# A change to a kernel

A Trainium2 kernel in raw Bass. Each change is traced through the code before it is run; then its result is given, and at the end why.

## The reference

~~~python
import numpy as np
import jax
import jax.numpy as jnp
def _softmax(x, axis=-1):
    return jax.nn.softmax(x, axis=axis)
def _gelu(x):
    return jax.nn.gelu(x, approximate=True)
def _silu(x):
    return jax.nn.silu(x)
def _sigmoid(x):
    return jax.nn.sigmoid(x)
def _layernorm(x, axis=-1, eps=1e-05):
    m = jnp.mean(x, axis=axis, keepdims=True)
    v = jnp.var(x, axis=axis, keepdims=True)
    return (x - m) / jnp.sqrt(v + eps)
def _scatter_add(tgt, idx, src, axis=0):
    return tgt.at[idx].add(src)
def _segment_sum(src, seg, n):
    return jax.ops.segment_sum(src, seg, n)
kernel_name = 'mk_adj_resnorm_d1_adj_r2_49085e'
def setup_inputs(seed: int=0):
    np.random.seed(seed)
    _w = jnp.asarray
    def _rec_inputs():
        import jax
        import jax.numpy as jnp
        _gk = jax.random.key(seed)
        x = -0.0006008 + 1.001 * jax.random.normal(jax.random.fold_in(_gk, 1), (8192, 128), jnp.float32)
        _a = jax.random.bernoulli(jax.random.fold_in(_gk, 2), 0.000976562, (8192, 8192))
        _a = jnp.logical_or(_a, jnp.eye(8192, dtype=bool))
        _af = _a.astype(jnp.float32)
        _af = _af * jax.random.uniform(jax.random.fold_in(_gk, 3), (8192, 8192), jnp.float32, 0.05, 1)
        adj = _af
        return (x, adj)
    x, adj = _rec_inputs()
    def _L0_gnn_setup():
        import jax, jax.numpy as jnp
        import numpy as np
        N = 5000
        F = 128
        key = jax.random.key(seed)
        k1, k2 = jax.random.split(key)
        x = jax.random.normal(k1, (N, F), dtype=jnp.float32)
        A = jax.random.uniform(k2, (N, N), dtype=jnp.float32)
        W = jnp.ones((F,), dtype=jnp.float32)
        return {'input': x, 'A': A, 'W': W}
    _L0_gnn_all = _L0_gnn_setup()
    _L0_gnn_in = {k: v for k, v in _L0_gnn_all.items() if k in ('W',)}
    del _L0_gnn_all
    return {'x': x, 'adj': adj, 'L0_gnn_W': _L0_gnn_in['W']}
def reference(x, adj, L0_gnn_W):
    import jax
    import jax.numpy as jnp
    def _L0_gnn_ref(input, A, W):
        import jax, jax.numpy as jnp
        import numpy as np
        N = 5000
        F = 128
        hidden = input * W
        return A @ hidden
    x = _layernorm(x + _L0_gnn_ref(x, adj, L0_gnn_W), axis=-1)
    return x
_drawn_inputs = setup_inputs
def setup_inputs(seed=0):
    import zlib
    import numpy as np
    out = dict(_drawn_inputs(seed))
    spreads = {'L0_gnn_W': (1.0, 0.2)}
    factors = {}
    for name, (base, spread) in spreads.items():
        noise = np.random.default_rng([zlib.crc32(name.encode()), seed]).standard_normal(out[name].shape)
        drawn = base * np.exp(spread * noise) if base else spread * noise
        out[name] = jnp.asarray(drawn.astype(out[name].dtype))
    for name, factor in factors.items():
        out[name] = (out[name] * factor).astype(out[name].dtype)
    return out
~~~

## The kernel

This version passes the check below.

~~~python
from contextlib import ExitStack
import concourse.bass as bass
from concourse import mybir
F32 = mybir.dt.float32
F32R = mybir.dt.float32r
U16 = mybir.dt.uint16
ALU = mybir.AluOpType
ACT = mybir.ActivationFunctionType
P = 128
ROWS = 512
CHUNKS = 4
EPS = 1e-5
LINE = 2048
RAW = 6
HI = 3
LO = 3
XSEMS = 4
OUT = 2
BANKS = 7
FIRST = 6
QUARTERS = 18
HALVED = 30
FINE = 4
LAG = 3
APART = 10
LAP = 3
WARM = (7, 3)
LAST = 2
ON_PE = 1
COPY_AFTER = 2
PLANES_AFTER = 3
DMA_TURN_AFTER = 4 + RAW
JOIN_AFTER = 11
RESIDUAL_AFTER = 12
SOONER = 2
STATS_AFTER = 13
VARIANCE_AFTER = 14
ROOT_AFTER = 16
NORM_AFTER = 17
ROWS_AFTER = 19
STORE_AFTER = 27
def tile_at(t, tpg):
    if t < FIRST * tpg:
        return t % FIRST, t // FIRST
    return t // tpg, t % tpg
def resnorm_program(nc, x, head, adj, w, ident, xT, out):
    _, TPG, F = x.shape
    F //= CHUNKS
    TILES = QUARTERS + adj.shape[0]
    GROUPS = TILES // TPG
    BLOCKS = ROWS // P
    assert F == P and GROUPS == TPG and CHUNKS * F == ROWS
    assert FINE <= FIRST and QUARTERS % RAW == 0 and HALVED % RAW == 0 and FIRST < BANKS
    PACED = QUARTERS + HALVED
    assert LAG < CHUNKS
    assert (GROUPS - 1 - FIRST) % LAP == 0 and LAP * TPG % HI == 0 and LAP * TPG % LO == 0
    assert FIRST * TPG % HI == 0 and FIRST * TPG % LO == 0 and ON_PE == 1 and FIRST >= BANKS - 1
    def last_tile(g):
        return FIRST * (TPG - 1) + g if g < FIRST else (g + 1) * TPG - 1
    def epilogue_from(g):
        if g == 0:
            return last_tile(FIRST - 1)
        return max(last_tile(g), epilogue_from(g - 1) + APART)
    def by_dma(g):
        return g < GROUPS - ON_PE
    def epilogue_of(t, after):
        return [g for g in range(GROUPS - 1) if epilogue_from(g) + after == t]
    def turned_of(t, after):
        return [g for g in range(GROUPS - 1)
                if epilogue_from(g) + after - (SOONER if g == GROUPS - 2 else 0) == t]
    def parts(n):
        return [slice(i * CHUNKS // n, (i + 1) * CHUNKS // n) for i in range(n)]
    def loads(t):
        return parts(CHUNKS if t < QUARTERS else 2 if t < PACED else 1)
    def pieces(t):
        return parts(CHUNKS if t < FINE else 2 if t < PACED else 1)
    def high_pieces(t):
        return parts(CHUNKS if t < PACED else 1)
    def made(t, i=None):
        done = sum(len(pieces(u)) for u in range(min(t, PACED))) + max(t - PACED, 0)
        return done + (len(pieces(t)) if i is None else i + 1)
    def high_made(t, chunks):
        done = sum(len(high_pieces(u)) for u in range(min(t, PACED))) + max(t - PACED, 0)
        return done + (chunks.stop if t < PACED else 1)
    def whole_high_made(t):
        return t + (PACED * (CHUNKS - 1) + 1)
    def whole_made(t):
        return t + (FINE * CHUNKS + (PACED - FINE) * 2 + 1 - PACED)
    def turn_of(g, b0=0):
        return g - (GROUPS - ON_PE) + (2 if b0 else 1)
    WHOLE = [(g, 0, BLOCKS) for g in range(GROUPS - 1)]
    HALVES = [(GROUPS - 1, 0, BLOCKS // 2), (GROUPS - 1, BLOCKS // 2, BLOCKS)]
    def unit(g, b0):
        return g + (1 if b0 else 0)
    def last_bank(h):
        return (GROUPS + h) % BANKS
    with ExitStack() as ctx:
        def sb(name, shape, dt=F32, align=LINE):
            return ctx.enter_context(nc.sbuf_tensor(name, shape, dt, align_bytes=align))
        def sem(name):
            return ctx.enter_context(nc.semaphore(name))
        x_sb = sb("x_sb", [P, TPG, CHUNKS * F])
        x_hi = sb("x_hi", [P, TPG, CHUNKS * F], F32R)
        x_lo = sb("x_lo", [P, TPG, CHUNKS * F], F32R)
        raw = sb("raw", [P, RAW, CHUNKS, ROWS])
        a_hi = sb("a_hi", [P, HI, CHUNKS, ROWS], F32R)
        a_lo = sb("a_lo", [P, LO, CHUNKS, ROWS], F32R)
        yT = sb("yT", [P, ROWS])
        planes = sb("planes", [P, 2, ROWS], U16)
        turned_planes = sb("turned_planes", [P, 2 * BLOCKS, F], U16)
        z = sb("z", [P, BLOCKS * F])
        o_sb = sb("o_sb", [P, OUT, BLOCKS, F])
        ident_sb = sb("ident_sb", [P, P])
        w_sb = sb("w_sb", [P, 1], align=32)
        stats = sb("stats", [P, BLOCKS, 6], align=32)
        moments = sb("moments", [P, BLOCKS, 2], align=32)
        neg_half = sb("neg_half", [P, BLOCKS], align=32)
        root = sb("root", [P, BLOCKS], align=32)
        rstd0 = sb("rstd0", [P, BLOCKS], align=32)
        newton = sb("newton", [P, BLOCKS], align=32)
        shift = sb("shift", [P, BLOCKS], align=32)
        rstd = sb("rstd", [P, BLOCKS], align=32)
        neg_mean = sb("neg_mean", [P, 1], align=32)
        centred = sb("centred", [P, F], align=32)
        eps = sb("eps", [P, 1], align=32)
        sums = ctx.enter_context(nc.psum_tensor("sums", [P, BANKS, ROWS], F32))
        turned = ctx.enter_context(nc.psum_tensor("turned", [P, BLOCKS * F], F32))
        def last_turned(b):
            return turned if b < BLOCKS // 2 else sums[:, last_bank(b)]
        def z_of(g, b):
            return (z if by_dma(g) else turned if g < GROUPS - 1 else last_turned(b))[:, b * F:(b + 1) * F]
        def halves_of(words):
            return words[:, :].bitcast(U16).rearrange("p (r h) -> p h r", h=2)
        consts_loaded = sem("consts_loaded")
        x_loaded = [sem(f"x_loaded{i}") for i in range(XSEMS)]
        xT_loaded = sem("xT_loaded")
        quarter_loaded = [[sem(f"quarter_loaded{s}_{c}") for c in range(CHUNKS)] for s in range(RAW)]
        half_loaded = [[sem(f"half_loaded{s}_{h}") for h in range(2)] for s in range(RAW)]
        tile_loaded = [sem(f"tile_loaded{s}") for s in range(RAW)]
        first_x_loaded = sem("first_x_loaded")
        zeros_made = sem("zeros_made")
        x_hi_made = sem("x_hi_made")
        x_lo_made = sem("x_lo_made")
        hi_made = sem("hi_made")
        lo_made = sem("lo_made")
        tile_used = sem("tile_used")
        weighed = sem("weighed")
        planes_made = sem("planes_made")
        planes_turned = sem("planes_turned")
        banks_left = sem("banks_left")
        z_joined = sem("z_joined")
        z_made = sem("z_made")
        sums_turned = sem("sums_turned")
        early_turned = sem("early_turned")
        hi_used = sem("hi_used")
        neg_mean_made = sem("neg_mean_made")
        centred_made = sem("centred_made")
        last_row_made = sem("last_row_made")
        eps_made = sem("eps_made")
        half_summed = sem("half_summed")
        half_joined = sem("half_joined")
        stats_made = sem("stats_made")
        moments_made = sem("moments_made")
        neg_half_made = sem("neg_half_made")
        root_made = sem("root_made")
        rstd0_made = sem("rstd0_made")
        newton_made = sem("newton_made")
        rstd_made = sem("rstd_made")
        shift_made = sem("shift_made")
        rows_made = sem("rows_made")
        end_rows_made = sem("end_rows_made")
        rows_stored = [sem(f"rows_stored{i}") for i in range(OUT)]
        CONSTS = 2 * 16
        def out_free(g):
            return rows_stored[g % OUT], 16 * (g // OUT)
        def piece_landed(t, i):
            if t < QUARTERS:
                return quarter_loaded[t % RAW][i], 16 * (t // RAW + 1)
            if t < PACED:
                return half_loaded[t % RAW][i], 16 * ((t - QUARTERS) // RAW + 1)
            return tile_loaded[t % RAW], 16 * ((t - PACED) // RAW + 1)
        def hi_of(t, chunks):
            if t < TILES - 2:
                return a_hi[:, t % HI, chunks]
            return (x_lo if t == TILES - 1 else x_hi)[:, 0:CHUNKS][:, chunks]
        def lo_of(t, chunks):
            if t < TILES - 1:
                return a_lo[:, t % LO, chunks]
            return x_lo[:, CHUNKS:2 * CHUNKS][:, chunks]
        block = ctx.enter_context(nc.Block())
        @block.sync
        def _(sp):
            def load_x(k):
                if k >= XSEMS:
                    sp.wait_ge(x_hi_made, k - XSEMS + 2)
                fs = slice(F if k == 0 else 0, CHUNKS * F)
                sp.dma_start(x_sb[:, k, fs], x[:, k, fs]).then_inc(x_loaded[k % XSEMS], 16)
            def load(t):
                if t >= RAW:
                    sp.wait_ge(lo_made, made(t - RAW))
                for i, cs in enumerate(loads(t)):
                    landed, _ = piece_landed(t, i)
                    if t >= QUARTERS:
                        sp.dma_start(raw[:, t % RAW, cs], adj[t - QUARTERS, :, cs]).then_inc(landed, 16)
                    elif (t, i) != (0, 0):
                        sp.dma_start(raw[:, t % RAW, i], head[t, i]).then_inc(landed, 16)
            def store(g, b0, b1):
                if b0 == 0:
                    sp.wait_ge(rows_made, g * BLOCKS + b1)
                else:
                    sp.wait_ge(end_rows_made, b1 - b0)
                sp.dma_start(out[g, :, b0:b1], o_sb[:, g % OUT, b0:b1]).then_inc(rows_stored[g % OUT], 16)
            def turn(g):
                sp.wait_ge(planes_made, g + 1)
                if g:
                    sp.wait_ge(z_joined, g)
                sp.dma_start_transpose(turned_planes[:, :, :], planes[:, :, :]).then_inc(planes_turned, 16)
            sp.dma_start(x_sb[:, 0, 0:F], x[:, 0, 0:F]).then_inc(first_x_loaded, 16)
            for t in range(TILES):
                g, k = tile_at(t, TPG)
                if t == 0:
                    load_x(0)
                elif (t + 2) % FIRST == 0 and t + 2 < FIRST * TPG:
                    load_x((t + 2) // FIRST)
                load(t)
                if t == 8 * FIRST:
                    sp.dma_start(w_sb[:, :], w).then_inc(consts_loaded, 16)
                    sp.dma_start(ident_sb[:, :], ident).then_inc(consts_loaded, 16)
                if t == TILES - 4 * TPG:
                    sp.wait_ge(x_lo_made, ON_PE)
                    sp.wait_ge(z_made, ON_PE)
                    for i in range(ON_PE):
                        sp.dma_start(x_sb[:, i], xT[i]).then_inc(xT_loaded, 16)
                for done in epilogue_of(t, DMA_TURN_AFTER):
                    turn(done)
                for done in turned_of(t, STORE_AFTER):
                    store(*WHOLE[done])
            for done in range(GROUPS - 1):
                if done not in [g for t in range(TILES) for g in turned_of(t, STORE_AFTER)]:
                    store(*WHOLE[done])
            store(*HALVES[0])
            store(GROUPS - 1, BLOCKS // 2, BLOCKS - 1)
            for g in range(GROUPS - OUT, GROUPS):
                stored, count = out_free(g + OUT)
                sp.wait_ge(stored, count + (2 * 16 if g == GROUPS - 1 else 0))
        @block.scalar
        def _(act):
            LAST_BLOCK = BLOCKS - 1
            def split_x(k):
                fs = slice(F if k == 0 else 0, CHUNKS * F)
                act.wait_ge(x_loaded[k % XSEMS], 16 * (k // XSEMS + 1))
                act.activation(x_hi[:, k, fs], x_sb[:, k, fs], ACT.Copy).then_inc(x_hi_made, 1)
            def split_tile(t):
                if t >= TILES - 2:
                    act.wait_ge(tile_used, (GROUPS - 1) * TPG + 2 * CHUNKS)
                elif t >= HI:
                    act.wait_ge(lo_made, made(t - HI))
                    act.wait_ge(hi_used, t - HI + 1)
                for i, cs in enumerate(high_pieces(t)):
                    landed, count = piece_landed(t, i * len(loads(t)) // len(high_pieces(t)))
                    act.wait_ge(landed, count)
                    act.activation(hi_of(t, cs), raw[:, t % RAW, cs], ACT.Copy).then_inc(hi_made, 1)
                    if (t, i) == (0, 0):
                        split_x(0)
            def copy_sums(g):
                act.wait_ge(tile_used, last_tile(g) + 1)
                if g:
                    act.wait_ge(planes_made, g)
                else:
                    act.wait_ge(consts_loaded, CONSTS)
                act.activation(yT[:, :], sums[:, g % BANKS], ACT.Copy, scale=w_sb[:, 0:1])\
                   .then_inc(banks_left, 1)
            def split_planes(g):
                act.wait_ge(banks_left, g + 2)
                if g:
                    act.wait_ge(planes_turned, 16 * g)
                act.activation(planes[:, :, :], halves_of(yT), ACT.Copy).then_inc(planes_made, 1)
            def join_planes(g):
                act.wait_ge(planes_turned, 16 * (g + 1))
                if g:
                    act.wait_ge(rows_made, BLOCKS * g)
                act.activation(halves_of(z), turned_planes[:, :, :], ACT.Copy).then_inc(z_joined, 1)
            def take_root(g, b0, b1):
                act.wait_ge(moments_made, g * BLOCKS + b1)
                if g and b0 == 0:
                    act.wait_ge(rstd_made, g)
                act.activation(root[:, b0:b1], moments[:, b0:b1, 1], ACT.Sqrt, bias=eps[:, 0:1])\
                   .then_inc(root_made, 1)
            def rows(g):
                act.wait_ge(shift_made, g + 1)
                if g >= OUT:
                    act.wait_ge(*out_free(g))
                for b in range(BLOCKS):
                    act.activation(o_sb[:, g % OUT, b], z_of(g, b), ACT.Identity, bias=shift[:, b:b + 1],
                                   scale=rstd[:, b:b + 1]).then_inc(rows_made, 1)
            def first_rows(g, b0, b1):
                act.wait_ge(shift_made, g + 1)
                act.wait_ge(*out_free(g))
                for b in range(b0, b1):
                    act.activation(o_sb[:, g % OUT, b], z_of(g, b), ACT.Identity, bias=shift[:, b:b + 1],
                                   scale=rstd[:, b:b + 1]).then_inc(rows_made, 1)
            def last_row():
                g, b = GROUPS - 1, LAST_BLOCK
                act.wait_ge(neg_mean_made, 1)
                act.activation(centred[:, :], z_of(g, b), ACT.Identity, bias=neg_mean[:, 0:1]).then_inc(centred_made, 1)
                act.wait_ge(centred_made, 1)
                act.wait_ge(rstd_made, GROUPS + 1)
                act.wait_ge(*out_free(g))
                act.activation(o_sb[:, g % OUT, b], centred[:, :], ACT.Copy, scale=rstd[:, b:b + 1]).then_inc(last_row_made, 1)
                act.wait_ge(last_row_made, 1)
                act.dma_start(out[g, :, b:b + 1], o_sb[:, g % OUT, b:b + 1]).then_inc(rows_stored[g % OUT], 16)
            act.dma_start(raw[:, 0, 0], head[0, 0]).then_inc(quarter_loaded[0][0], 16)
            act.activation(root[0:1, 0:1], nc.const_aps.tensor(1.0, (1, 1), F32), ACT.Sqrt)\
               .then_inc(banks_left, 1)
            act.wait_ge(eps_made, 1)
            act.wait_ge(first_x_loaded, 16)
            act.activation(x_hi[:, 0, 0:F], x_sb[:, 0, 0:F], ACT.Copy).then_inc(x_hi_made, 1)
            for t in range(TILES):
                g, k = tile_at(t, TPG)
                split_tile(t)
                if (t + 2) % FIRST == 0 and t + 2 < FIRST * TPG:
                    split_x((t + 2) // FIRST)
                for done in epilogue_of(t, COPY_AFTER):
                    copy_sums(done)
                for done in epilogue_of(t, PLANES_AFTER):
                    split_planes(done)
                for done in turned_of(t, JOIN_AFTER):
                    join_planes(done)
                for done in turned_of(t, ROOT_AFTER):
                    take_root(*WHOLE[done])
                for done in turned_of(t, ROWS_AFTER):
                    if done < GROUPS - 2:
                        rows(done)
            rows(GROUPS - 2)
            first, second = HALVES
            take_root(*first)
            first_rows(*first)
            take_root(*second)
            last_row()
        @block.gpsimd
        def _(pool):
            for k in range(TPG):
                pool.wait_ge(x_hi_made, k + 2)
                if k == TPG - 1:
                    pool.wait_ge(tile_used, 1)
                pool.tensor_tensor(x_lo[:, k], x_sb[:, k], x_hi[:, k].bitcast(F32), ALU.subtract).then_inc(x_lo_made, 1)
        @block.vector
        def _(vec):
            def split_tile(t):
                if LO <= t < TILES - 1:
                    vec.wait_ge(tile_used, t - LO + 1)
                for i, cs in enumerate(pieces(t)):
                    vec.wait_ge(hi_made, high_made(t, cs))
                    vec.tensor_tensor(lo_of(t, cs), raw[:, t % RAW, cs],
                                      hi_of(t, cs).bitcast(F32), ALU.subtract).then_inc(lo_made, 1)
            def weigh(g):
                vec.wait_ge(tile_used, TILES - LAST)
                vec.wait_ge(xT_loaded, 16 * ON_PE)
                vec.wait_ge(planes_made, g)
                vec.scalar_tensor_tensor(out=yT[:, :], in0=sums[:, g % BANKS], scalar=w_sb[:, 0:1],
                                         in1=x_sb[:, g - (GROUPS - ON_PE)], op0=ALU.mult, op1=ALU.add)\
                   .then_inc(weighed, 1)
            def join(g, b0, b1):
                h = unit(0, b0)
                vec.wait_ge(half_summed, h + 1)
                vec.wait_ge(weighed, ON_PE)
                vec.scalar_tensor_tensor(out=yT[:, b0 * P:b1 * P], in0=sums[:, last_bank(h), b0 * P:b1 * P],
                                         scalar=w_sb[:, 0:1], in1=yT[:, b0 * P:b1 * P],
                                         op0=ALU.mult, op1=ALU.add).then_inc(half_joined, 1)
            def residual(g):
                vec.wait_ge(z_joined, g + 1)
                vec.tensor_tensor(z[:, :], z[:, :], x_sb[:, g], ALU.add).then_inc(z_made, 1)
            def statistics(g, b0, b1):
                for b in range(b0, b1):
                    vec.bn_stats(stats[:, b], z_of(g, b)).then_inc(stats_made, 1)
            def variance(g, b0, b1):
                if g and b0 == 0:
                    vec.wait_ge(shift_made, g)
                for b in range(b0, b1):
                    vec.wait_ge(stats_made, g * BLOCKS + b + 1)
                    vec.bn_aggr(moments[:, b], stats[:, b]).then_inc(moments_made, 1)
                vec.wait_ge(moments_made, g * BLOCKS + b1)
                vec.tensor_scalar(neg_half[:, b0:b1], moments[:, b0:b1, 1], -0.5, -0.5 * EPS,
                                  ALU.mult, ALU.add).then_inc(neg_half_made, 1)
            def mean_of_last():
                vec.tensor_scalar(neg_mean[:, :], moments[:, BLOCKS - 1, 0:1], -1.0, None, ALU.mult)\
                   .then_inc(neg_mean_made, 1)
            def refine(g, b0, b1):
                u = unit(g, b0)
                vec.wait_ge(root_made, u + 1)
                vec.reciprocal(rstd0[:, b0:b1], root[:, b0:b1]).then_inc(rstd0_made, 1)
                vec.wait_ge(rstd0_made, u + 1)
                vec.wait_ge(neg_half_made, u + 1)
                vec.tensor_tensor(newton[:, b0:b1], neg_half[:, b0:b1], rstd0[:, b0:b1], ALU.mult)\
                   .then_inc(newton_made, 1)
                vec.wait_ge(newton_made, 2 * u + 1)
                vec.tensor_tensor(newton[:, b0:b1], newton[:, b0:b1], rstd0[:, b0:b1], ALU.mult)\
                   .then_inc(newton_made, 1)
                vec.wait_ge(newton_made, 2 * u + 2)
                if g and b0 == 0:
                    vec.wait_ge(rows_made, g * BLOCKS)
                vec.scalar_tensor_tensor(out=rstd[:, b0:b1], in0=newton[:, b0:b1], scalar=1.5,
                                         in1=rstd0[:, b0:b1], op0=ALU.add, op1=ALU.mult)\
                   .then_inc(rstd_made, 1)
            def shift_of(g, b0, b1):
                vec.wait_ge(rstd_made, g + 1)
                vec.scalar_tensor_tensor(out=shift[:, b0:b1], in0=moments[:, b0:b1, 0], scalar=-1.0, in1=rstd[:, b0:b1],
                                         op0=ALU.mult, op1=ALU.mult).then_inc(shift_made, 1)
            def end_rows(g, b0, b1):
                vec.wait_ge(rstd_made, unit(g, b0) + 1)
                vec.wait_ge(*out_free(g))
                for b in range(b0, b1):
                    vec.tensor_scalar(o_sb[:, g % OUT, b], z_of(g, b), moments[:, b, 0:1], rstd[:, b:b + 1],
                                      ALU.subtract, ALU.mult).then_inc(end_rows_made, 1)
            vec.memset(x_lo[:, TPG - 1].bitcast(F32), 0.0).then_inc(zeros_made, 1)
            vec.memset(eps[:, :], EPS).then_inc(eps_made, 1)
            for t in range(TILES):
                split_tile(t)
                for done in turned_of(t, RESIDUAL_AFTER):
                    residual(done)
                for done in turned_of(t, STATS_AFTER):
                    vec.wait_ge(z_made, done + 1)
                    statistics(*WHOLE[done])
                for done in turned_of(t, VARIANCE_AFTER):
                    variance(*WHOLE[done])
                for done in turned_of(t, NORM_AFTER):
                    refine(*WHOLE[done])
                    shift_of(*WHOLE[done])
            first, second = HALVES
            weigh(GROUPS - 1)
            join(*first)
            vec.wait_ge(sums_turned, turn_of(*first[:2]))
            statistics(*first)
            variance(*first)
            refine(*first)
            shift_of(*first)
            join(*second)
            vec.wait_ge(early_turned, 1)
            statistics(GROUPS - 1, BLOCKS // 2, BLOCKS - 1)
            vec.wait_ge(sums_turned, turn_of(*second[:2]))
            statistics(GROUPS - 1, BLOCKS - 1, BLOCKS)
            variance(*second)
            mean_of_last()
            refine(*second)
            end_rows(GROUPS - 1, BLOCKS // 2, BLOCKS - 1)
        @block.tensor
        def _(pe):
            def zeros(n):
                for _ in range(n):
                    pe.matmul(sums[:, BANKS - 1], x_lo[:, TPG - 1, 0:P], x_lo[:, TPG - 1], start=True, stop=True)
            def high_chunk(t, c):
                g, k = tile_at(t, TPG)
                if t % FIRST == 0 and c < 2:
                    pe.wait_ge(x_hi_made, c + 1 if t == 0 else k + 2)
                pe.wait_ge(hi_made, high_made(t, slice(c, c + 1)))
                pe.matmul(sums[:, g % BANKS], x_hi[:, k, c * F:(c + 1) * F], hi_of(t, c),
                          start=(k == 0 and c == 0), stop=False)
            def rest_chunk(t, c):
                g, k = tile_at(t, TPG)
                if g == 0 and c == 0:
                    pe.wait_ge(x_lo_made, k + 1)
                mm = pe.matmul(sums[:, g % BANKS], x_lo[:, k, c * F:(c + 1) * F], hi_of(t, c),
                               start=False, stop=False)
                if c == CHUNKS - 1:
                    mm.then_inc(hi_used, 1)
            def low_chunk(t, c):
                g, k = tile_at(t, TPG)
                pe.wait_ge(lo_made, made(t, c * len(pieces(t)) // CHUNKS))
                mm = pe.matmul(sums[:, g % BANKS], x_hi[:, k, c * F:(c + 1) * F], lo_of(t, c),
                               start=False, stop=False)
                if c == CHUNKS - 1:
                    mm.then_inc(tile_used, 1)
            def first_products():
                zeros(WARM[0])
                high_chunk(0, 0)
                low_chunk(0, 0)
                zeros(WARM[1])
                high_chunk(0, 1)
                rest_chunk(0, 0)
                rest_chunk(0, 1)
                for c in range(2, CHUNKS):
                    high_chunk(0, c)
                    rest_chunk(0, c)
            def paced_products(t):
                for c in range(CHUNKS):
                    high_chunk(t, c)
                    rest_chunk(t, c)
                    behind = t * CHUNKS + c - LAG
                    low_chunk(behind // CHUNKS, behind % CHUNKS)
            def products(t, g, k, bank, hi, lo, end):
                if isinstance(g, int) and g == 0:
                    pe.wait_ge(x_hi_made, k + 2)
                    pe.wait_ge(x_lo_made, k + 1)
                pe.wait_ge(hi_made, whole_high_made(t))
                for c in range(CHUNKS):
                    pe.matmul(sums[:, bank], x_hi[:, k, c * F:(c + 1) * F], a_hi[:, hi, c],
                              start=(k == 0 and c == 0), stop=False)
                for c in range(CHUNKS):
                    mm = pe.matmul(sums[:, bank], x_lo[:, k, c * F:(c + 1) * F], a_hi[:, hi, c],
                                   start=False, stop=False)
                mm.then_inc(hi_used, 1)
                pe.wait_ge(lo_made, whole_made(t))
                for c in range(CHUNKS):
                    mm = pe.matmul(sums[:, bank], x_hi[:, k, c * F:(c + 1) * F], a_lo[:, lo, c],
                                   start=False, stop=(end and c == CHUNKS - 1))
                mm.then_inc(tile_used, 1)
            def group(g, after):
                pe.wait_ge(banks_left, g - BANKS + 2)
                for k in range(TPG):
                    s = after * TPG + k
                    products(g * TPG + k, g, k, g % BANKS, s % HI, s % LO, k == TPG - 1)
            def last_products(t, b0, b1, between=None):
                _, k = tile_at(t, TPG)
                rows = slice(b0 * P, b1 * P)
                bank = last_bank(unit(0, b0))
                pe.wait_ge(hi_made, high_made(t, slice(0, CHUNKS)))
                for c in range(CHUNKS):
                    pe.matmul(sums[:, bank, rows], x_hi[:, k, c * F:(c + 1) * F], hi_of(t, c)[:, rows],
                              start=(t == TILES - LAST and c == 0), stop=False)
                for c in range(CHUNKS):
                    pe.matmul(sums[:, bank, rows], x_lo[:, k, c * F:(c + 1) * F], hi_of(t, c)[:, rows],
                              start=False, stop=False)
                if between:
                    turn(*between)
                pe.wait_ge(lo_made, made(t))
                for c in range(CHUNKS):
                    mm = pe.matmul(sums[:, bank, rows], x_hi[:, k, c * F:(c + 1) * F], lo_of(t, c)[:, rows],
                                   start=False, stop=(t == TILES - 1 and c == CHUNKS - 1))
                return mm
            def turn(g, b0, b1):
                pe.wait_ge(half_joined, unit(0, b0) + 1)
                pe.wait_ge(consts_loaded, CONSTS)
                for b in range(b0, b1):
                    mm = pe.transpose(z_of(g, b), yT[:, b * P:(b + 1) * P], ident_sb[:, :])
                    if g == GROUPS - 1 and b0 and b < b1 - 1:
                        mm.then_inc(early_turned, 1)
                mm.then_inc(sums_turned, 1)
            pe.wait_ge(zeros_made, 1)
            first_products()
            for t in range(1, PACED):
                paced_products(t)
            for c in range(CHUNKS - LAG, CHUNKS):
                low_chunk(PACED - 1, c)
            for t in range(PACED, FIRST * TPG):
                g, k = tile_at(t, TPG)
                products(t, g, k, g, t % HI, t % LO, k == TPG - 1)
            with pe.Fori(FIRST, GROUPS - 1, LAP) as g:
                for after in range(LAP):
                    group(g + after, after)
            pe.wait_ge(banks_left, GROUPS - 1 - BANKS + 2)
            for t in range((GROUPS - 1) * TPG, TILES - LAST):
                g, k = tile_at(t, TPG)
                products(t, g, k, g % BANKS, t % HI, t % LO, t == TILES - LAST - 1)
            first, second = HALVES
            for t in range(TILES - LAST, TILES):
                mm = last_products(t, *first[1:])
            mm.then_inc(half_summed, 1)
            for t in range(TILES - LAST, TILES):
                mm = last_products(t, *second[1:], between=first if t == TILES - LAST else None)
            mm.then_inc(half_summed, 1)
            turn(*second)
def kernel(x, adj, L0_gnn_W):
    import numpy as np
    import concourse.bacc as bacc
    from concourse.bass_utils import run_bass_kernel_spmd
    n, f = x.shape
    groups, chunks = n // ROWS, n // P
    tiles = chunks // CHUNKS
    adj_t = np.asarray(adj).reshape(groups, ROWS, tiles, CHUNKS, P).transpose(0, 2, 4, 3, 1)
    order = [tile_at(t, tiles) for t in range(groups * tiles)]
    arrays = {
        "x_l": np.ascontiguousarray(np.asarray(x).reshape(chunks, P, f).transpose(1, 0, 2))
               .reshape(P, tiles, CHUNKS * f),
        "head_l": np.stack([adj_t[g, k].transpose(1, 0, 2) for g, k in order[:QUARTERS]]),
        "adj_l": np.stack([adj_t[g, k] for g, k in order[QUARTERS:]]),
        "w_l": np.asarray(L0_gnn_W).reshape(f, 1),
        "ident_l": np.eye(P, dtype=np.float32),
        "xT_l": np.ascontiguousarray(np.asarray(x).reshape(groups, ROWS, f)[-ON_PE:].transpose(0, 2, 1)),
    }
    nc = bacc.Bacc("TRN2", target_bir_lowering=False, num_devices=1)
    aps = [nc.dram_tensor(name, a.shape, F32, kind="ExternalInput").ap() for name, a in arrays.items()]
    out = nc.dram_tensor("out_l", [groups, P, ROWS // P, f], F32, kind="ExternalOutput").ap()
    resnorm_program(nc, *aps, out)
    r = run_bass_kernel_spmd(nc, [arrays], core_ids=[0])
    return r.results[0]["out_l"].transpose(0, 2, 1, 3).reshape(n, f)
~~~

## The check

Each version is built for the chip and then run in the instruction-level simulator with its race detector on. The run must end, and the outputs must be finite and agree with the reference within bounds. A version can fail by a data race, a semaphore race, a deadlock, NaN or inf, wrong values, a read of memory that it has not written, or a refusal by the build. The simulator fills memory that was never written with NaN and refuses most reads of bytes that still belong to an earlier tile.

## Change 1, to the kernel above

~~~diff
--- before.py
+++ after.py
@@ -16,13 +16,15 @@
 LO = 3
 XSEMS = 4
 OUT = 2
-BANKS = 7
+BANKS = 8
 FIRST = 6
+WIDE = 2
 QUARTERS = 18
 HALVED = 30
 FINE = 4
 LAG = 3
 APART = 10
+LOOP = 9
 LAP = 3
 WARM = (7, 3)
 LAST = 2
@@ -32,16 +34,24 @@
 DMA_TURN_AFTER = 4 + RAW
 JOIN_AFTER = 11
 RESIDUAL_AFTER = 12
-SOONER = 2
+SOONER = 1
 STATS_AFTER = 13
 VARIANCE_AFTER = 14
 ROOT_AFTER = 16
 NORM_AFTER = 17
 ROWS_AFTER = 19
 STORE_AFTER = 27
+def first_of(k):
+    return k * BANKS if k <= WIDE else WIDE * BANKS + (k - WIDE) * FIRST
 def tile_at(t, tpg):
-    if t < FIRST * tpg:
-        return t % FIRST, t // FIRST
+    if t < first_of(WIDE):
+        return t % BANKS, t // BANKS
+    if t < first_of(tpg):
+        t -= first_of(WIDE)
+        return t % FIRST, WIDE + t // FIRST
+    if t < BANKS * tpg:
+        t -= first_of(tpg)
+        return FIRST + t // (tpg - WIDE), WIDE + t % (tpg - WIDE)
     return t // tpg, t % tpg
 def resnorm_program(nc, x, head, adj, w, ident, xT, out):
     _, TPG, F = x.shape
@@ -51,12 +61,14 @@
     BLOCKS = ROWS // P
     assert F == P and GROUPS == TPG and CHUNKS * F == ROWS
     assert FINE <= FIRST and QUARTERS % RAW == 0 and HALVED % RAW == 0 and FIRST < BANKS
+    new_x = [first_of(k) for k in range(TPG)]
     PACED = QUARTERS + HALVED
     assert LAG < CHUNKS
-    assert (GROUPS - 1 - FIRST) % LAP == 0 and LAP * TPG % HI == 0 and LAP * TPG % LO == 0
-    assert FIRST * TPG % HI == 0 and FIRST * TPG % LO == 0 and ON_PE == 1 and FIRST >= BANKS - 1
+    assert (GROUPS - 1 - LOOP) % LAP == 0 and LAP * TPG % HI == 0 and LAP * TPG % LO == 0
+    assert LOOP * TPG % HI == 0 and LOOP * TPG % LO == 0 and ON_PE == 1 and LOOP >= BANKS
+    assert PACED <= first_of(TPG)
     def last_tile(g):
-        return FIRST * (TPG - 1) + g if g < FIRST else (g + 1) * TPG - 1
+        return max(t for t in range(TILES) if tile_at(t, TPG)[0] == g)
     def epilogue_from(g):
         if g == 0:
             return last_tile(FIRST - 1)
@@ -92,6 +104,7 @@
     HALVES = [(GROUPS - 1, 0, BLOCKS // 2), (GROUPS - 1, BLOCKS // 2, BLOCKS)]
     def unit(g, b0):
         return g + (1 if b0 else 0)
+    TURN_BANK = (GROUPS + 4) % BANKS
     def last_bank(h):
         return (GROUPS + h) % BANKS
     with ExitStack() as ctx:
@@ -124,7 +137,7 @@
         centred = sb("centred", [P, F], align=32)
         eps = sb("eps", [P, 1], align=32)
         sums = ctx.enter_context(nc.psum_tensor("sums", [P, BANKS, ROWS], F32))
-        turned = ctx.enter_context(nc.psum_tensor("turned", [P, BLOCKS * F], F32))
+        turned = sums[:, TURN_BANK]
         def last_turned(b):
             return turned if b < BLOCKS // 2 else sums[:, last_bank(b)]
         def z_of(g, b):
@@ -147,7 +160,7 @@
         weighed = sem("weighed")
         planes_made = sem("planes_made")
         planes_turned = sem("planes_turned")
-        banks_left = sem("banks_left")
+        sums_copied = sem("sums_copied")
         z_joined = sem("z_joined")
         z_made = sem("z_made")
         sums_turned = sem("sums_turned")
@@ -220,8 +233,8 @@
                 g, k = tile_at(t, TPG)
                 if t == 0:
                     load_x(0)
-                elif (t + 2) % FIRST == 0 and t + 2 < FIRST * TPG:
-                    load_x((t + 2) // FIRST)
+                elif t + 2 in new_x:
+                    load_x(new_x.index(t + 2))
                 load(t)
                 if t == 8 * FIRST:
                     sp.dma_start(w_sb[:, :], w).then_inc(consts_loaded, 16)
@@ -269,9 +282,9 @@
                 else:
                     act.wait_ge(consts_loaded, CONSTS)
                 act.activation(yT[:, :], sums[:, g % BANKS], ACT.Copy, scale=w_sb[:, 0:1])\
-                   .then_inc(banks_left, 1)
+                   .then_inc(sums_copied, 1)
             def split_planes(g):
-                act.wait_ge(banks_left, g + 2)
+                act.wait_ge(sums_copied, g + 1)
                 if g:
                     act.wait_ge(planes_turned, 16 * g)
                 act.activation(planes[:, :, :], halves_of(yT), ACT.Copy).then_inc(planes_made, 1)
@@ -310,16 +323,15 @@
                 act.wait_ge(last_row_made, 1)
                 act.dma_start(out[g, :, b:b + 1], o_sb[:, g % OUT, b:b + 1]).then_inc(rows_stored[g % OUT], 16)
             act.dma_start(raw[:, 0, 0], head[0, 0]).then_inc(quarter_loaded[0][0], 16)
-            act.activation(root[0:1, 0:1], nc.const_aps.tensor(1.0, (1, 1), F32), ACT.Sqrt)\
-               .then_inc(banks_left, 1)
+            act.activation(root[0:1, 0:1], nc.const_aps.tensor(1.0, (1, 1), F32), ACT.Sqrt)
             act.wait_ge(eps_made, 1)
             act.wait_ge(first_x_loaded, 16)
             act.activation(x_hi[:, 0, 0:F], x_sb[:, 0, 0:F], ACT.Copy).then_inc(x_hi_made, 1)
             for t in range(TILES):
                 g, k = tile_at(t, TPG)
                 split_tile(t)
-                if (t + 2) % FIRST == 0 and t + 2 < FIRST * TPG:
-                    split_x((t + 2) // FIRST)
+                if t + 2 in new_x:
+                    split_x(new_x.index(t + 2))
                 for done in epilogue_of(t, COPY_AFTER):
                     copy_sums(done)
                 for done in epilogue_of(t, PLANES_AFTER):
@@ -450,7 +462,7 @@
                     pe.matmul(sums[:, BANKS - 1], x_lo[:, TPG - 1, 0:P], x_lo[:, TPG - 1], start=True, stop=True)
             def high_chunk(t, c):
                 g, k = tile_at(t, TPG)
-                if t % FIRST == 0 and c < 2:
+                if g == 0 and c < 2:
                     pe.wait_ge(x_hi_made, c + 1 if t == 0 else k + 2)
                 pe.wait_ge(hi_made, high_made(t, slice(c, c + 1)))
                 pe.matmul(sums[:, g % BANKS], x_hi[:, k, c * F:(c + 1) * F], hi_of(t, c),
@@ -504,10 +516,10 @@
                     mm = pe.matmul(sums[:, bank], x_hi[:, k, c * F:(c + 1) * F], a_lo[:, lo, c],
                                    start=False, stop=(end and c == CHUNKS - 1))
                 mm.then_inc(tile_used, 1)
-            def group(g, after):
-                pe.wait_ge(banks_left, g - BANKS + 2)
+            def group(g, like):
+                pe.wait_ge(sums_copied, g - BANKS + 1)
                 for k in range(TPG):
-                    s = after * TPG + k
+                    s = like * TPG + k
                     products(g * TPG + k, g, k, g % BANKS, s % HI, s % LO, k == TPG - 1)
             def last_products(t, b0, b1, between=None):
                 _, k = tile_at(t, TPG)
@@ -541,13 +553,15 @@
                 paced_products(t)
             for c in range(CHUNKS - LAG, CHUNKS):
                 low_chunk(PACED - 1, c)
-            for t in range(PACED, FIRST * TPG):
+            for t in range(PACED, BANKS * TPG):
                 g, k = tile_at(t, TPG)
                 products(t, g, k, g, t % HI, t % LO, k == TPG - 1)
-            with pe.Fori(FIRST, GROUPS - 1, LAP) as g:
+            for g in range(BANKS, LOOP):
+                group(g, g)
+            with pe.Fori(LOOP, GROUPS - 1, LAP) as g:
                 for after in range(LAP):
-                    group(g + after, after)
-            pe.wait_ge(banks_left, GROUPS - 1 - BANKS + 2)
+                    group(g + after, LOOP + after)
+            pe.wait_ge(sums_copied, GROUPS + 5 - BANKS)
             for t in range((GROUPS - 1) * TPG, TILES - LAST):
                 g, k = tile_at(t, TPG)
                 products(t, g, k, g % BANKS, t % HI, t % LO, t == TILES - LAST - 1)
~~~

### Trace

1. Hunks, in order.
 - Constants: `BANKS` 7→8, new `WIDE = 2`, `LOOP = 9`, `SOONER` 2→1.
 - `first_of` is new, and `tile_at` gives a new tile order.
 - `new_x`, new asserts, and `last_tile` by search.
 - `TURN_BANK`; `turned` becomes an alias of `sums[:, TURN_BANK]`.
 - `banks_left` becomes `sums_copied`.
 - `load_x` and `split_x` are triggered by `new_x`.
 - `copy_sums` increments `sums_copied`; `split_planes` waits for g+1.
 - The warm-up Sqrt loses its increment.
 - `high_chunk` waits when g == 0.
 - `group(g, like)`; the unrolled range, the Fori range and the last bank wait change.

2. Sizes. TPG = GROUPS = 16, TILES = 256, PACED = 48. PSUM was 7 banks plus `turned`; it is now 8 × 2 KiB = 16 KiB per partition, exactly full. The asserts hold: (15−9)%3 = 0, 48%3 = 0, 144%3 = 0, LOOP 9 ≥ 8, PACED 48 ≤ first_of(16) = 16+84 = 100.

3. Does `tile_at` visit each (g, k) once?
 - t 0..15 gives g 0..7 with k 0,1.
 - t 16..99 gives g 0..5 with k 2..15 (84 tiles).
 - t 100..127 gives g 6 then 7 with k 2..15 (28 tiles).
 - From 128 on it is t//16.
 All are covered once, and the host's `order` uses the same function, so the `head` and `adj` contents match.

4. x loads. `new_x` = 0, 8, 16, 22, …, 94. SP and ACT both issue k=1 at t=6, k=2 at t=14 and k=15 at t=92. `load_x(4)` waits `x_hi_made` ≥ 2, which split_x(0) supplies. PE reaches each new k first at g=0: t=8 waits ≥ 3 and t=94 waits ≥ 17, which equals the final count 2+15. The old test `t % FIRST == 0` would have missed t=8; `if g == 0 and c < 2` catches it. `rest_chunk` and `products` wait for `x_lo_made` at g=0 too. Groups 6 and 7 from t=100 use k values already waited for.

5. Accumulation. Could the warm-up zeros in bank 7 disturb group 7? They all come inside `first_products`; tile 7 (g=7, k=0) starts bank 7 later in PE order with `start=(k == 0 and c == 0)`. The Trainium skill's PSUM page says such a start clears the flags of that bank only, so eight interleaved groups in eight banks stay separate. Every k=0 tile lies at t<8 or begins its own later group.

6. Slots. Tiles 48..127 use t%3. `group(8, 8)` gives s = 128+k = t. In the Fori, g=9 gives s = (9+after)·16+k = t; g=12 differs by 48, a multiple of 3. Groups 9..14 are covered, and group 15 follows unrolled. Semaphore targets use the true t.

7. Bank reuse. `sums_copied` is incremented only by `copy_sums`, so value n means groups 0..n−1 have been read. Group 8 waits 1 (bank 0, former group 0); group 9 waits 2; group 14 waits 7 (bank 6, group 6). The last wait is 16+5−8 = 13. Group 15 uses bank 7 (needs 8); the halves use banks 0 and 1 (9 and 10); the late transposes use banks 2 and 3 (11 and 12); `turned`, bank 4, held group 12 and needs 13. The wait covers them all.

8. Last tiles and schedule. `last_tile` is 94..99 for g<6, then 113, 127, 143, …. `epilogue_from` is 99, 109, …, 229 for g=13, and 239 for g=14. `copy_sums` waits for last_tile+1; even for g=14 that tile equals `epilogue_from`, and the copy is at 241. `tile_used` rises in PE order, so the sums are whole.

9. Can PE's wait for 13 deadlock? copy(12) stands at ACT tile 221. It needs `tile_used` ≥ 208 and `planes_made` ≥ 12. ACT at 221 needs only earlier tiles used, and PE is not blocked before tile 240. Group 8 at tile 128 needs the copy at 101. No cycle there.

10. The tail with APART 10 between 13 and 14. Rows(13) is at 248, join(14) at 239+11−1 = 249. Join waits `rows_made` ≥ 56, issued one tile earlier on ACT; with the old SOONER it would have sat at 248 ahead of rows. SP's turn(14) is at 249: it needs planes (ACT 242) and `z_joined` ≥ 14 (join(13), 240). `load(249)` precedes the turn, so ACT can reach its join. Residual is at 250, statistics 251, variance 252 (`shift_made` ≥ 14 from 246), root 254, norm 255: still inside the loop. ACT's root at 254 needs VectorE only through 252, which needs `tile_used` ≥ 250; hi tiles through 252 are already made.

11. Stores. 229+27 = 256 drops store(13) from the loop; the remainder loop issues 13 and then 14. `first_rows` of group 15 waits for `rows_stored[1]` ≥ 112, that is stores 1..13. Those need only `rows_made` 56, which is available. rows(14) needs stores 0..12, the last at 246. No circular wait.

12. Bank conflicts at the end. PE transposes b=0,1 into bank 4 while VectorE may read bank 7 or 0; then PE writes bank 1 while VectorE and then ACT read bank 4. VectorE's bank 4 reads end before `shift_made`, on which `first_rows` waits. The last transposes use separate banks 2 and 3; `end_rows` reads bank 2 and `last_row` bank 3. copy(13) and copy(14) touch banks 5 and 6 only. The 2-D alias slices like the existing `sums[:, last_bank(b)]`.

13. The removed increment. The warm-up Sqrt writes `root[0:1, 0:1]` with nothing signalling its end. Is take_root(0)'s write at tile 115 ordered after it? The Trainium skill's PSUM page calls the ScalarE queue strict FIFO, and many later ACT instructions increment semaphores that VectorE waits on before `moments_made`. `moments_made` gates take_root, so an earlier ACT write is finished by then if completions follow that FIFO. The value is never read: each `reciprocal` waits `root_made`. A small residual doubt remains over how the detector counts an instruction with no increment of its own.

14. Weighing. Counts, bank owners and the changed order agree. The riskiest new access is the transpose into bank 4, closed by `pe.wait_ge(sums_copied, GROUPS + 5 - BANKS)`; second is the unsignalled `root` write. The forecast is that the version passes.

Verdict before the run: it passes the check (chance of passing: 84 in 100).

### Result

The version passed the check.

## Why change 1 passed

A near version failed with a data race:

~~~text
PsumBankConflict: PSUM bank conflict (core 0): PE WRITE(sums) and the earlier Activation READ(sums) both use PSUM bank 2, partitions 0-31, and nothing orders them: the earlier instruction is Activation instruction #542 and engine PE is only synchronized with Activation instructions through #540.
Prior Instruction I-2369 : ACT Activation out=[dt.float32@o_sb_set+640:[[1024, 128], [1, 128]]] in=[dt.float32@sums_set+1152:[[4096, 128], [1, 128]], dt.float32@shift_set+1:[[4, 128], [1, 1]], dt.float32@rstd_set+1:[[4, 128], [1, 1]], 0] func=ActivationFunctionType.Identity  update:S[rows_made]++1
[cut]
~~~

From that version to this one:

~~~diff
--- before.py
+++ after.py
@@ -105,5 +105,5 @@
     def unit(g, b0):
         return g + (1 if b0 else 0)
-    TURN_BANK = (GROUPS + 2) % BANKS
+    TURN_BANK = (GROUPS + 4) % BANKS
     def last_bank(h):
         return (GROUPS + h) % BANKS
@@ -562,5 +562,5 @@
                 for after in range(LAP):
                     group(g + after, LOOP + after)
-            pe.wait_ge(sums_copied, GROUPS + 3 - BANKS)
+            pe.wait_ge(sums_copied, GROUPS + 5 - BANKS)
             for t in range((GROUPS - 1) * TPG, TILES - LAST):
                 g, k = tile_at(t, TPG)
~~~

PSUM is full at eight banks, so `turned` now aliases a bank of `sums`. In the tail, `last_bank` gives bank 0 and 1 to the two half sums and, through `last_turned`, bank 2 and 3 to blocks 2 and 3. `first_rows` on ScalarE still reads `turned` for blocks 0 and 1 when `turn(*second)` may write those banks. That turn waits for `half_joined` and `consts_loaded`, not for the `rows_made` of group 15. Only different banks keep the two apart: `TURN_BANK = (GROUPS + 4) % BANKS` is bank 4.

The near version had `(GROUPS + 2) % BANKS`, bank 2, the same as block 2's. Its message shows the pair: `sums_set+1152` is 2 × 512 + 128, block 1 in bank 2, and the output `o_sb_set+640` is slot 1, block 1, so this is `first_rows` of group 15. The PE write is the transpose of block 2: after `turn(*first)`, which the read depends on, it is the only PE write to bank 2. The rule is the message's, and the Trainium skill's PSUM page has it too: two engines must not use one bank and quadrant unordered.

The other changed line raises the `sums_copied` target from 11 to 13. It orders copies of older groups and cannot order `first_rows`.

The trace in hindsight. The forecast was right, and step 12 decided it: "The last transposes use separate banks 2 and 3", with `turned` in bank 4. Step 14 is true of bank 4's old sums, "closed by `pe.wait_ge(sums_copied, GROUPS + 5 - BANKS)`", but that is not the hazard that failed the near version. What separates the reads of bank 4 from the late writes is `TURN_BANK`. The old sums are covered even without that wait: `turn` waits `half_joined`, `join` waits `weighed`, and `weigh` waits `planes_made` ≥ 15, after all 15 copies. Step 12 is false in "while VectorE may read bank 7 or 0": the first turn waits `half_joined` ≥ 1, by which both reads have ended. Step 11's "stores 1..13" are the seven odd groups, 7 × 16 = 112. Step 13's doubt about the unsignalled `root` write is settled for the checker only; a chip was not run.

To carry over. When a separate PSUM tensor becomes an alias of one bank in a rotation, list every other user of that bank, those after the alias's last read included, and check that each one is ordered with the alias's writes and reads or sits in another bank or quadrant; a wait for the bank's former sums says nothing about later writes.
